# A change to a kernel

A Trainium2 kernel in raw Bass for eight cores. Each change is traced through the code before it is run; then its result is given, and at the end why.

## The inputs

From the reference program:

~~~python
kernel_name = 'mk_hybrid_d1_jaxref_r8_ad1b65'
~~~

The reference program's inputs, by name, type and shape, before any split over the cores:

~~~text
L0_attn_a_x: float32 [4, 1024, 128]
L0_attn_a_w_qkv: float32 [384, 128]
L0_attn_a_b_qkv: float32 [384]
L0_attn_a_w_o: float32 [128, 128]
L0_attn_a_b_o: float32 [128]
L0_attn_b_Wq: float32 [128, 128]
L0_attn_b_bq: float32 [128]
L0_attn_b_Wk: float32 [128, 128]
L0_attn_b_bk: float32 [128]
L0_attn_b_Wv: float32 [128, 128]
L0_attn_b_bv: float32 [128]
L0_attn_b_Wo: float32 [128, 128]
L0_attn_b_bo: float32 [128]
L0_ffn_Wg: float32 [8, 128]
L0_ffn_W1: float32 [8, 352, 128]
L0_ffn_W2: float32 [8, 352, 128]
L0_ffn_W3: float32 [8, 128, 352]
~~~

## The kernel

This version passes the check below. Parts that the changes do not touch are left out, as marked.

~~~python
from contextlib import ExitStack
import concourse.bass as bass
from concourse import mybir
F32 = mybir.dt.float32
F32R = mybir.dt.float32r
I32 = mybir.dt.int32
U32 = mybir.dt.uint32
ALU = mybir.AluOpType
ACT = mybir.ActivationFunctionType
AX_X = mybir.AxisListType.X
CORES = 8
P = 128
B, N, D = 4, 1024, 128
# ... lines 14 to 16 left out
E, HID, TOP = 8, 352, 2
# ... lines 18 to 21 left out
CT = 4
CHUNK = CT * P
HID_PARTS = -(-HID // P)
HID_PAD = HID_PARTS * P
ROUND = 1.5 * 2.0 ** 30
assert P == 128
def slots(tiles):
    return TOP * tiles + E - 1
MAX_SLOTS = slots(TILES)
EVEN_SLOTS = MAX_SLOTS + MAX_SLOTS % 2
HID_RING = 3
GH = 4
GROUPS = NB // GH
STRIP = P // GH
# ... lines 36 to 42 left out
    def sb(self, name, shape, dt=F32):
        return self.ctx.enter_context(self.nc.sbuf_tensor(name, shape, dt))
    def sem(self, name):
        return self.ctx.enter_context(self.nc.semaphore(name))
PACKS = {
    "pack_first": (("ident", (P,)), ("wkv_a", (2 * D,)), ("bkv_a", (2 * D,))),
    "pack_fold": (("wq_a", (D,)), ("wo_a", (D,)), ("bq_a", (P,)), ("bo_a", (D,)), ("head_mask", (P,))),
    "pack_r": (("wg", (E,)), ("iota", (E,)), ("before", (P,)), ("ones", (P,)), ("minus_iota", (P,)), ("slot_code", (EVEN_SLOTS,)),
# ... lines 51 to 54 left out
def size(shape):
    n = 1
    for count in shape:
        n *= count
    return n
class Pack:
# ... lines 61 to 63 left out
    def __getitem__(self, name):
        at = 0
        for other, shape in PACKS[self.name]:
            if other == name:
                part = self.all[:, at:at + size(shape)]
# ... lines 69 to 73 left out
            at += size(shape)
        raise KeyError(name)
class Steps:
    def __init__(self, eng, sem):
        self.eng, self.sem, self.n = eng, sem, 0
    def did(self, ins):
        ins.then_inc(self.sem, 1)
        self.n += 1
        return self.n
    def wait(self, n):
        self.eng.wait_ge(self.sem, n)
# ... lines 85 to 87 left out
    def sb(self, name, shape, dt=F32):
        return self.ctx.enter_context(self.nc.sbuf_tensor(f"{self.tag}_{name}", shape, dt))
    def psum(self, name, shape):
        return self.ctx.enter_context(self.nc.psum_tensor(f"{self.tag}_{name}", shape, F32))
    def sem(self, name):
        return self.c.sem(f"{self.tag}_{name}")
def keep_warm(nc, dst, src, count):
    for _ in range(count):
        nc.tensor.matmul(dst, src[:, 0:P], src, start=True, stop=True)
class Norm:
# ... lines 98 to 108 left out
    def sums(self, own, tiles):
        for t in tiles:
            own.did(self.nc.vector.bn_stats(self.stats[:, t, :], self.c.x[:, t, :]))
    def variances(self, own, tiles):
        nc = self.nc
        own.wait(own.n)
        for t in tiles:
            done = own.did(nc.vector.bn_aggr(self.moments[:, t, :], self.stats[:, t, :]))
        own.wait(done)
        at = slice(tiles[0], tiles[-1] + 1)
        nc.vector.tensor_scalar(self.std[:, at], self.moments[:, at, 1], EPS, None, ALU.add).then_inc(self.var_ready, 1)
    def root_by_pool(self, pool, tiles, count):
        at = slice(tiles[0], tiles[-1] + 1)
        pool.wait_ge(self.var_ready, count)
        self.nc.gpsimd.tensor_tensor(self.std[:, at], self.std[:, at], self.c.minus_half[:, at], ALU.pow).then_inc(self.std_ready, 1)
    def root(self, act, tiles, count):
        at = slice(tiles[0], tiles[-1] + 1)
        act.wait_ge(self.var_ready, count)
        self.nc.scalar.activation(self.std[:, at], self.std[:, at], ACT.Sqrt).then_inc(self.std_ready, 1)
    def invert(self, dve, own, tiles, count):
        at = slice(tiles[0], tiles[-1] + 1)
        dve.wait_ge(self.std_ready, count)
        if self.by_pool:
            return
        own.wait(own.did(self.nc.vector.reciprocal(self.std[:, at], self.std[:, at])))
    def invert_for_scalar(self, dve, own, tiles, count, ready):
        at = slice(tiles[0], tiles[-1] + 1)
        self.invert(dve, own, tiles, count)
        self.nc.vector.scalar_tensor_tensor(out=self.shift[:, at], in0=self.moments[:, at, 0], scalar=-1.0, in1=self.std[:, at],
                                            op0=ALU.mult, op1=ALU.mult).then_inc(ready, 1)
# ... lines 139 to 141 left out
    def apply(self, dst, t):
        return self.nc.vector.tensor_scalar(dst, self.c.x[:, t, :], self.moments[:, t, 0:1], self.std[:, t:t + 1],
                                            ALU.subtract, ALU.mult)
class Padded:
    BY_VECTOR, BY_SCALAR = (0, 1), (2, 3)
    def __init__(self, nc, c, ctx):
        self.nc, self.c = nc, c
        def sb(name, shape, dt=F32):
            return ctx.enter_context(nc.sbuf_tensor(name, shape, dt))
        self.k_pad = [[sb(f"k_pad{u}_{h}", [P, N], F32R) for h in range(GH)] for u in range(2)]
        self.v_all = sb("v_all", [P, TILES, NB, STRIP])
        self.hid = [sb(f"hid{u}", [P, HID_PAD]) for u in range(HID_RING)]
    def zero(self, done):
        for hid in self.hid:
            self.nc.gpsimd.memset(hid[:, HID:], 0.0).then_inc(done, 1)
        for pads in self.k_pad:
            for pad in pads:
                self.nc.gpsimd.memset(pad[:].bitcast(F32), 0.0).then_inc(done, 1)
        half = TILES // 2
        for a in (0, half):
            self.nc.gpsimd.memset(self.v_all[:, a:a + half], 0.0).then_inc(done, 1)
def attention_a(nc, c, io, padded, norm, next_norm):
    HALVES = ((0, CT), (CT, TILES))
    with ExitStack() as ctx:
# ... lines 166 to 170 left out
        xnt = s.sb("xnt", [P, N])
# ... lines 172 to 176 left out
        warm = s.sb("warm", [P, CHUNK])
        rooted = s.sb("rooted", [P, 1])
        p_t = [s.psum(f"p_t{u}", [P, CHUNK]) for u in range(2)]
        p_kv = [s.psum(f"p_kv{n}", [P, 512]) for n in range(2)]
        p_fold = s.psum("p_fold", [P, 4, D])
        p_y = [s.psum(f"p_y{u}", [P, CT, D]) for u in range(2)]
# ... lines 183 to 188 left out
        xt_ready = s.sem("xt_ready")
# ... lines 190 to 199 left out
        y_ready = s.sem("y_ready")
# ... lines 201 to 207 left out
        def _(sp):
# ... lines 209 to 212 left out
            sp.dma_start(c.pack_r.all[:], io["pack_r"]).then_inc(later_in, 16)
            for e in range(0, E, E // 4):
                at = slice(e, e + E // 4)
                sp.dma_start(c.w_in[:, at], io["w_in"][:, at]).then_inc(later_in, 16)
            for e in range(0, E, E // 2):
                at = slice(e, e + E // 2)
                sp.dma_start(c.w_out[:, at], io["w_out"][:, at]).then_inc(later_in, 16)
# ... lines 220 to 226 left out
        def _(act):
            act.wait_ge(warmed, 1)
            nc.scalar.activation(rooted[:], warm[:, 0:1], ACT.Sqrt)
            for u, (lo, hi) in enumerate(HALVES):
                norm.root(act, range(lo, hi), u + 1)
            for u, (lo, hi) in enumerate(HALVES):
                act.wait_ge(xt_ready, u + 1)
                nc.scalar.activation(xnt[:, lo * P:hi * P], p_t[u][:], ACT.Copy).then_inc(xnt_ready, 1)
            act.wait_ge(vkwo_ready, 1)
            nc.scalar.activation(vk_wo[:], p_fold[:, 1], ACT.Copy).then_inc(vkwo_copied, 1)
            act.wait_ge(fold_ready, 1)
            nc.scalar.activation(fold[:], p_fold[:, 2], ACT.Copy).then_inc(fold_copied, 1)
# ... lines 239 to 244 left out
        def _(dve):
            own = Steps(dve, own_step)
            nc.vector.memset(warm[:], 1.0).then_inc(warmed, 1)
            for u, (lo, hi) in enumerate(HALVES):
                dve.wait_ge(x_in[u], 16)
                norm.statistics(own, range(lo, hi))
            for u, (lo, hi) in enumerate(HALVES):
                norm.invert(dve, own, range(lo, hi), u + 1)
                for t in range(lo, hi):
                    last = norm.apply(xn[:, t, :], t)
                last.then_inc(xn_ready, 1)
            dve.wait_ge(first_here, 16)
            for n in range(TILES):
                dve.wait_ge(kv_ready, n + 1)
                if n >= 4:
                    dve.wait_ge(vk_ready, n - 3)
                nc.vector.tensor_tensor(kv[n % 4][:], p_kv[n % 2][:, 0:2 * D], bkv, ALU.add).then_inc(kv_copied, 1)
            dve.wait_ge(fold_here, 16)
            dve.wait_ge(vk_ready, TILES)
            nc.vector.tensor_tensor(vk[:], p_fold[:, 0], mask, ALU.mult).then_inc(vk_masked, 1)
            dve.wait_ge(fold_copied, 1)
            nc.vector.tensor_tensor(bias[:], p_fold[:, 3], bo, ALU.add).then_inc(biased, 1)
            dve.wait_ge(biased, 1)
            for u, (lo, hi) in enumerate(HALVES):
                own.did(nc.vector.tensor_tensor(c.x[:, lo:hi, :], c.x[:, lo:hi, :],
                                                bias[:].unsqueeze(1).broadcast_to([P, CT, D]), ALU.add))
            for u, (lo, hi) in enumerate(HALVES):
                dve.wait_ge(y_ready, u + 1)
                own.wait(own.n)
                nc.vector.tensor_tensor(c.x[:, lo:hi, :], c.x[:, lo:hi, :], p_y[u][:], ALU.add).then_inc(x_done, 1)
                if u:
                    next_norm.invert_for_scalar(dve, own, range(0, CT), 1, next_inverted)
                dve.wait_ge(x_done, u + 1)
                next_norm.statistics(own, range(lo, hi))
        @block.tensor
        def _(pe):
            def vk_of(n):
                pe.wait_ge(kv_copied, n + 1)
                nc.tensor.matmul(p_fold[:, 0], kv[n % 4][:, D:2 * D], kv[n % 4][:, 0:D],
                                 start=n == 0, stop=n == TILES - 1).then_inc(vk_ready, 1)
            pe.wait_ge(warmed, 1)
            keep_warm(nc, p_y[0][:].rearrange("p t d -> p (t d)"), warm[:], WARM_FIRST)
            pe.wait_ge(first_here, 16)
            for u, (lo, hi) in enumerate(HALVES):
                pe.wait_ge(xn_ready, u + 1)
                for t in range(lo, hi):
                    last = nc.tensor.transpose(p_t[u][:, (t - lo) * P:(t - lo + 1) * P], xn[:, t, :], c.ident)
                last.then_inc(xt_ready, 1)
            for n in range(TILES):
                pe.wait_ge(xnt_ready, n // CT + 1)
                if n >= 2:
                    pe.wait_ge(kv_copied, n - 1)
                nc.tensor.matmul(p_kv[n % 2][:, 0:2 * D], xnt[:, n * P:(n + 1) * P], wkv,
                                 start=True, stop=True).then_inc(kv_ready, 1)
                if n >= 1:
                    vk_of(n - 1)
            vk_of(TILES - 1)
            pe.wait_ge(fold_here, 16)
            pe.wait_ge(vk_masked, 1)
            nc.tensor.matmul(p_fold[:, 1], vk[:], wo, start=True, stop=True).then_inc(vkwo_ready, 1)
            pe.wait_ge(vkwo_copied, 1)
            nc.tensor.matmul(p_fold[:, 2], wq, vk_wo[:], start=True, stop=True)
            nc.tensor.matmul(p_fold[:, 3], bq, vk_wo[:], start=True, stop=True).then_inc(fold_ready, 1)
            pe.wait_ge(fold_copied, 1)
            for u, (lo, hi) in enumerate(HALVES):
                for t in range(lo, hi):
                    last = nc.tensor.matmul(p_y[u][:, t - lo, :], xnt[:, t * P:(t + 1) * P], fold[:], start=True, stop=True)
                last.then_inc(y_ready, 1)
            keep_warm(nc, p_t[0][:], xnt[:, 0:CHUNK], WARM_LAST)
def feed_forward(nc, c, padded, tag, T, norm, next_norm=None, out=None):
    S = slots(T)
    ROWS = TOP * T * P
    HALF = T // 2
    HALVES = ((0, HALF), (HALF, T))
# ... lines 319 to 325 stand in the diff
        first = T == TILES
        rows = c.pack_r["rows1" if first else "rows2"]
        spare = c.pack_r["spare"][:, 0:S + S % 2]
        x_rows, y_rows = c.x_rows[0:T * P, :], c.y_rows
        x_table = x_rows.rearrange("(p t) d -> p t d", t=T)
        y_table = y_rows[0:ROWS, :].rearrange("(k p t) d -> p k t d", k=TOP, t=T)
        xnt = s.sb("xnt", [P, T * P])
        best = s.sb("best", [P, T, 8])
# ... lines 334 to 340 stand in the diff
        bases = s.sb("bases", [P, E + 1])
        place_of = s.sb("place_of", [P, T, E])
        placed = s.sb("placed", [P, T, TOP, E])
        place = s.sb("place", [P, T, TOP])
        code = s.sb("code", [P, T, TOP])
        minus_low = s.sb("minus_low", [P, T, TOP])
        unused = s.sb("unused", [P, CODES])
        in_slot = s.sb("in_slot", [P, ITEMS, CODES])
        slot_value = s.sb("slot_value", [P, ITEMS, CODES], F32R)
        at_row = s.sb("at_row", [P, ITEMS, P], F32R)
        y_index = s.sb("y_index", [P, CODES], I32)
        x_index = s.sb("x_index", [P, CODES], I32)
        ended = s.sb("ended", [1, S, E - 1])
# ... lines 354 to 368 stand in the diff
        xnt_copied = sem("xnt_copied")
        scores_ready = sem("scores_ready")
        consts_ready = sem("consts_ready")
        chosen_ready = sem("chosen_ready")
        rank_ready = sem("rank_ready")
        item_ready = sem("item_ready")
        table_ready = sem("table_ready")
        index_ready = sem("index_ready")
# ... lines 377 to 390 stand in the diff
        y_here = [sem(f"y_here{u}") for u in range(2)]
# ... lines 392 to 397 stand in the diff
            for u, (lo, hi) in enumerate(HALVES):
                if u:
                    sp.wait_ge(xn_ready, HALF)
                sp.dma_start(x_table[:, lo:hi], c.xn[:, lo:hi, :]).then_inc(x_stored, 16)
            sp.wait_ge(scattered, 16 * S)
            for u, (lo, hi) in enumerate(HALVES):
                sp.dma_start(y_in[u][:], y_table[:, :, lo:hi, :]).then_inc(y_here[u], 16)
            if out is not None:
                for u, (lo, hi) in enumerate(HALVES):
                    sp.wait_ge(x_added, (u + 1) * HALF)
                    sp.dma_start(out[:, lo:hi, :], c.x[:, lo:hi, :]).then_inc(stored, 16)
                sp.wait_ge(stored, 32)
        @block.gpsimd
        def _(pool):
            def gather(j):
                nc.gpsimd.indirect_dma_start(x_slot[:, j, :], None, x_rows,
                                             bass.IndirectOffsetOnAxis(ap=x_index[:, j:j + 1].bitcast(U32), axis=0)).then_inc(gathered[j % len(gathered)], 16)
            def scatter(j):
                pool.wait_ge(y_copied, j + 1)
                nc.gpsimd.indirect_dma_start(y_rows, bass.IndirectOffsetOnAxis(ap=y_index[:, j:j + 1].bitcast(U32), axis=0),
                                             y_slot[:, j, :], None).then_inc(scattered, 16)
            pool.wait_ge(x_stored, 32)
            pool.wait_ge(index_ready, 1)
            for j in range(AHEAD):
                gather(j)
            for j in range(S):
                if j + AHEAD < S:
                    gather(j + AHEAD)
                scatter(j)
        @block.scalar
        def _(act):
            nc.scalar.activation(before[:], c.pack_r["before"], ACT.Copy).then_inc(consts_ready, 1)
            nc.scalar.activation(ones[:], c.pack_r["ones"], ACT.Copy).then_inc(consts_ready, 1)
            for u, (lo, hi) in enumerate(HALVES):
# ... lines 432 to 454 stand in the diff
                    next_norm.root(act, range(lo, hi), u + 1)
                    if u == 0:
                        for t in range(lo, hi):
                            if t == lo:
                                act.wait_ge(next_shifted, 1)
                            next_norm.apply_by_scalar(c.xn[:, t, :], t)
        @block.vector
        def _(dve):
            own = Steps(dve, own_step)
            def then(ins):
# ... lines 465 to 470 stand in the diff
            for u, (lo, hi) in enumerate(HALVES):
                score = p_score[u][:, 0:HALF * E].rearrange("p (t e) -> p t e", t=HALF)
                dve.wait_ge(scores_ready, u + 1)
                for t in range(lo, hi):
                    last = own.did(nc.vector.max(best[:, t, :], score[:, t - lo, :]))
                own.wait(last)
                for t in range(lo, hi):
                    own.did(nc.vector.max_index(best_at[:, t, :], best[:, t, :], score[:, t - lo, :]))
            own.wait(own.n)
# ... lines 480 to 488 stand in the diff
            then(nc.vector.tensor_tensor(placed[:], onehot[:], place_of[:].unsqueeze(2).broadcast_to([P, T, TOP, E]), ALU.mult))
            then(nc.vector.tensor_reduce(place[:], placed[:], axis=AX_X, op=ALU.add))
            then(nc.vector.tensor_scalar(code[:], place[:], -(P - 1) / 2.0, ROUND, ALU.add, ALU.add))
            then(nc.vector.scalar_tensor_tensor(out=minus_low[:], in0=code[:], scalar=-ROUND, in1=place[:], op0=ALU.add, op1=ALU.subtract))
            items = code[:].rearrange("p t k -> p (t k)")
            then(nc.vector.tensor_tensor(in_slot[:], c.pack_r["slot_code"][:, 0:CODES].unsqueeze(1).broadcast_to([P, ITEMS, CODES]),
                                         items.unsqueeze(2).broadcast_to([P, ITEMS, CODES]), ALU.is_equal))
            own.did(nc.vector.tensor_tensor(
# ... lines 497 to 504 stand in the diff
            nc.vector.tensor_scalar(x_index[:], y_index[:], T * P - 1, None, ALU.bitwise_and).then_inc(index_ready, 1)
            then(nc.vector.tensor_tensor(ended[:], bases[0:1, 1:E].unsqueeze(1).broadcast_to([1, S, E - 1]),
# ... lines 507 to 523 stand in the diff
                    if k:
                        own.wait(own.n)
                    for t in range(lo, hi):
                        done = nc.vector.scalar_tensor_tensor(out=c.x[:, t, :], in0=y_in[u][:, k, t - lo, :], scalar=best[:, t, k:k + 1],
                                                              in1=c.x[:, t, :], op0=ALU.mult, op1=ALU.add)
                        if k:
                            done.then_inc(x_added, 1)
                        else:
                            own.did(done)
                if next_norm is not None:
                    if u:
                        next_norm.invert_for_scalar(dve, own, range(0, HALF), 1, next_shifted)
                    dve.wait_ge(x_added, (u + 1) * HALF)
                    next_norm.statistics(own, range(lo, hi))
# ... lines 538 to 544 stand in the diff
                        pe.wait_ge(xn_ready, t - lo + 1)
                    last = nc.tensor.transpose(p_xnt[u][:, (t - lo) * P:(t - lo + 1) * P], c.xn[:, t, :], c.ident)
                last.then_inc(xnt_ready, 1)
            for u, (lo, hi) in enumerate(HALVES):
                pe.wait_ge(xnt_copied, u + 1)
                for t in range(lo, hi):
                    last = nc.tensor.matmul(p_score[u][:, (t - lo) * E:(t - lo + 1) * E], xnt[:, t * P:(t + 1) * P], c.pack_r["wg"],
                                            start=True, stop=True)
                last.then_inc(scores_ready, 1)
# ... lines 554 to 604 stand in the diff
    UT = 2
    UQ = UT * P
    UNITS = GROUPS * OWN_TILES // UT
    HALF = N // 2
    PAIR = HALF // UQ
    PAIRS = TILES // PAIR
    SLOTS = GH * PAIRS
    LEAD = 7
    TWICE_AT = (1, 3, 5, 7, 9, 11)
    RING = 3
    O_COPY_AT, O_T_AT, O_AT = 2, 4, 5
    PASS_1 = {(0, i): [LEAD + i] for i in range(SLOTS - LEAD + 1)}
    behind = SLOTS + 1
    for step in range(1, UNITS):
        for i in range(SLOTS):
            through = min(behind + 1 + int(i in TWICE_AT), step * SLOTS + i + 1 + LEAD, UNITS * SLOTS)
            PASS_1[step, i] = list(range(behind, through))
            behind = through
    MAX_AT = [next(i for i in range(SLOTS) if (step + 1) * SLOTS - 1 in PASS_1[step, i]) for step in range(UNITS)]
    MAX_T_AT = [at + (1 if step == 0 else 3) for step, at in enumerate(MAX_AT)]
    ADD_MAX_AT = [at + (1 if step == 0 else 4) for step, at in enumerate(MAX_AT)]
    OUT_T_AT, OUT_COPY_AT, OUT_AT, OUT_ADD_AT = 8, 9, 11, 12
    assert UT * GH * 2 == SLOTS and RING * 2 < 8
    with ExitStack() as ctx:
        s = Stage(nc, c, ctx, tag)
        sem = s.sem
        whole = [s.sb(f"whole{u}", [P, HALF]) for u in range(2)]
        xn = c.xn
        xnt = [s.sb(f"xnt{u}", [P, HALF]) for u in range(2)]
        q_st = [s.sb(f"q_st{g}", [P, OWN], F32R) for g in range(GROUPS)]
        k_st = [s.sb(f"k_st{u}", [P, N], F32R) for u in range(2)]
        k_pad, v_all = padded.k_pad, padded.v_all
        low = [s.sb(f"low{n}", [P, HALF], F32R) for n in range(2)]
        bias = s.sb("bias", [P, D])
        row_max = [s.sb(f"row_max{u}", [P, UT, GH, 2]) for u in range(2)]
        unit_max = s.sb("unit_max", [P, UT, GH])
        neg_max = [s.sb(f"neg_max{u}", [P, UT, GH, STRIP]) for u in range(2)]
        prob = [s.sb(f"prob{n}", [P, PAIR, UQ]) for n in range(2 * GH)]
        o_t = [s.sb(f"o_t{u}", [P, UQ]) for u in range(2)]
        inv_den = s.sb("inv_den", [P, UT, GH])
        o_nat = s.sb("o_nat", [P, OWN_TILES, D])
        o_nat_t = [s.sb(f"o_nat_t{u}", [P, UQ]) for u in range(2)]
        bank = [s.psum(f"bank{n}", [P, HALF]) for n in range(8)]
        p_s, p_e, p_o, p_m = bank[0:RING], bank[RING:2 * RING], bank[6], bank[7]
        exp_warm = s.sb("exp_warm", [P, 1])
        WARM_LAST = 2
        LAST_UNIT = (UNITS - 1) * SLOTS
        E_LAST = [p_e[(LAST_UNIT + n) % RING] for n in range(RING)] + [p_s[1], p_s[2]]
        def e_bank(n):
            return p_e[n % RING] if n < LAST_UNIT else E_LAST[(n - LAST_UNIT) % len(E_LAST)]
        def e_before(n):
            i = n - LAST_UNIT
            if i < RING:
                return n - RING + 1
            return n - len(E_LAST) + 1 if i >= len(E_LAST) else 0
        own_step = sem("own_step")
        neg_zeroed = sem("neg_zeroed")
        ones_ready = sem("ones_ready")
        xn_ready = sem("xn_ready")
        xt_ready = sem("xt_ready")
        xnt_ready = sem("xnt_ready")
# ... lines 666 to 691 left out
        y_ready = sem("y_ready")
# ... lines 693 to 695 left out
        FREE = [bank[n] for n in (5, 6, 3, 4)]
# ... lines 697 to 700 left out
        def late(step, slot, after=0):
            return [n for n, (at, first) in LATE.items() if at * SLOTS + first == step * SLOTS + slot - after]
        def proj_bank(n):
            if n < FIRST:
                return (bank[5], bank[6], p_m)[n]
# ... lines 706 to 715 left out
        def strip(h):
            return slice(STRIP * h, STRIP * (h + 1))
        def alone(h, half):
            for heads, done in ((padded.BY_VECTOR, vector_alone), (padded.BY_SCALAR, scalar_alone)):
                if h in heads:
                    return done, half * len(heads) + heads.index(h) + 1
        def own_strip(h, half):
            at = slice(half * HALF, (half + 1) * HALF)
            return k_pad[0][h][strip(h), at], k_st[0][strip(h), at].bitcast(F32)
# ... lines 725 to 738 left out
        def _(pool):
# ... lines 740 to 742 left out
            for n in range(FIRST, len(PROJ)):
# ... lines 744 to 751 left out
                nc.gpsimd.tensor_tensor(stack_of(n), whole[n % 2][:], low[n % 2][:].bitcast(F32),
                                        ALU.subtract).then_inc(pool_stack_ready, 1)
                if n == len(PROJ) - 1:
                    own = c.x[:, 0:OWN_TILES, :]
                    pool.wait_ge(bias_copied, 1)
                    nc.gpsimd.tensor_tensor(own, own, bias[:].unsqueeze(1).broadcast_to([P, OWN_TILES, D]),
                                            ALU.add).then_inc(biased, 1)
# ... lines 759 to 761 left out
        def _(act):
            def copy_xt(u):
                act.wait_ge(xt_ready, u + 1)
                nc.scalar.activation(xnt[u][:], bank[3 + u][:], ACT.Copy).then_inc(xnt_ready, 1)
            def alone_of(half):
                act.wait_ge(stack_ready, 2 + half)
                for h in padded.BY_SCALAR:
                    dst, src = own_strip(h, half)
                    nc.scalar.activation(dst, src, ACT.Copy).then_inc(scalar_alone, 1)
            def low_of(n):
# ... lines 772 to 778 left out
                nc.scalar.activation(low[n % 2][:], proj_bank(n)[:], ACT.Identity, bias=low_bias, scale=low_rows).then_inc(low_ready, 1)
# ... lines 780 to 783 left out
            def copy_v(u):
                act.wait_ge(v_ready, u + 1)
                act.wait_ge(ones_ready, 1)
                nc.scalar.activation(v_all[:, u * CT:(u + 1) * CT, :, 0:DB],
                                     bank[3 + u][:].rearrange("p (t h d) -> p t h d", t=CT, h=NB), ACT.Copy).then_inc(v_copied, 1)
# ... lines 789 to 794 left out
            def copy_o(n):
# ... lines 796 to 798 left out
                nc.scalar.activation(o_t[n % 2][:], p_o[:, 0:UQ], ACT.Copy).then_inc(o_copied, 1)
            def copy_nat_t(n, src):
                act.wait_ge(nat_t_ready, n + 1)
                nc.scalar.activation(o_nat_t[n][:], src[:, 0:UQ], ACT.Copy).then_inc(nat_t_copied, 1)
            for u in range(2):
                copy_xt(u)
# ... lines 805 to 811 left out
            nc.scalar.activation(exp_warm[:], c.ident[:, 0:1], ACT.Exp)
# ... lines 813 to 829 left out
        def _(dve):
            own = Steps(dve, own_step)
            def stack(n):
# ... lines 833 to 835 left out
                nc.vector.scalar_tensor_tensor(out=stack_of(n), in0=proj_bank(n)[:], scalar=by_row, in1=low[n % 2][:].bitcast(F32),
                                               op0=ALU.add, op1=ALU.subtract).then_inc(stack_ready, 1)
# ... lines 838 to 845 left out
            def negate_max(u):
                rows = neg_max[u % 2]
                dve.wait_ge(max_done, (u + 1) * SLOTS)
                own.did(nc.vector.tensor_tensor(unit_max[:], row_max[u % 2][:, :, :, 0], row_max[u % 2][:, :, :, 1], ALU.max))
                own.wait(own.n)
                own.did(nc.vector.tensor_scalar(rows[:, :, :, MAX_ROW].bitcast(F32R), unit_max[:], -1.0, None, ALU.mult))
                own.wait(own.n)
                nc.vector.scalar_tensor_tensor(out=rows[:, :, :, MAX_ROW + 1].bitcast(F32R), in0=unit_max[:], scalar=-1.0,
                                               in1=rows[:, :, :, MAX_ROW], op0=ALU.mult, op1=ALU.subtract).then_inc(m_ready, 1)
            def add_max(u):
                g, at = unit(u)
                dve.wait_ge(mt_ready, u + 1)
                queries = q_st[g][:, at:at + UQ]
                nc.vector.tensor_tensor(queries, p_m[:, 0:UQ], queries.bitcast(F32), ALU.add).then_inc(qm_ready, 1)
            def scale_output(u):
                g, at = unit(u)
                dve.wait_ge(ot_ready, u + 1)
                heads = p_m[:, 0:UQ].rearrange("p (t h r) -> p t h r", t=UT, h=GH)
                own.did(nc.vector.reciprocal(inv_den[:], heads[:, :, :, DB]))
                own.wait(own.n)
                dst = o_nat[:, at // P:at // P + UT, g * GH * DB:(g + 1) * GH * DB].rearrange("p t (h d) -> p t h d", h=GH)
                nc.vector.tensor_tensor(dst, heads[:, :, :, 0:DB], inv_den[:].unsqueeze(3).broadcast_to([P, UT, GH, DB]),
                                        ALU.mult).then_inc(o_done, 1)
            def add_y(n, src):
                dve.wait_ge(y_ready, n + 1)
                tiles = range(n * UT, (n + 1) * UT)
                at = slice(tiles[0], tiles[-1] + 1)
                nc.vector.tensor_tensor(c.x[:, at, :], c.x[:, at, :], src[:, 0:UQ].rearrange("p (t d) -> p t d", t=UT),
                                        ALU.add).then_inc(x_added, 1)
# ... lines 875 to 877 left out
            for t in range(CT, TILES):
                last = norm.apply(xn[:, t, :], t)
            last.then_inc(xn_ready, 1)
# ... lines 881 to 890 left out
            nc.vector.tensor_tensor(bias[:], p_m[:, 0:D], c.pack_b["bo_b"], ALU.add).then_inc(bias_copied, 1)
# ... lines 892 to 910 left out
        def _(pe):
            def transposes(u):
                if u:
                    pe.wait_ge(xn_ready, 1)
                for t in range(CT):
                    last = nc.tensor.transpose(bank[3 + u][:, t * P:(t + 1) * P], xn[:, u * CT + t, :], c.ident)
                last.then_inc(xt_ready, 1)
            def project(n):
# ... lines 919 to 935 left out
                nc.tensor.matmul(proj_bank(n)[:], w[:, g, :], xnt[half][:], start=True, stop=True).then_inc(proj_ready, 1)
            def values(u):
                pe.wait_ge(xnt_ready, u + 1)
                for t in range(CT):
                    last = nc.tensor.matmul(bank[3 + u][:, t * P:(t + 1) * P], xnt[u][:, t * P:(t + 1) * P], c.pack_b["wv_b"],
                                            start=True, stop=True)
                last.then_inc(v_ready, 1)
# ... lines 943 to 945 left out
            def scores(n):
                u, t, h, half = tile_of(n)
                g, at = unit(u)
# ... lines 949 to 955 left out
                nc.tensor.matmul(p_s[n % RING][:], q_st[g][:, at + t * P:at + (t + 1) * P],
                                 k_pad[g % 2][h][:, half * HALF:(half + 1) * HALF], start=True, stop=True).then_inc(s_ready, 1)
            def transpose_max(u):
                pe.wait_ge(m_ready, u + 1)
                pe.wait_ge(bias_copied, 1)
                passed = [n for n, at in LATE.items() if at < (u, MAX_T_AT[u])]
                if passed:
                    pe.wait_ge(whole_ready, max(passed) - FIRST + 1)
                for t in range(UT):
                    last = nc.tensor.transpose(p_m[:, t * P:(t + 1) * P], neg_max[u % 2][:, t].rearrange("p h r -> p (h r)"), c.ident)
                last.then_inc(mt_ready, 1)
            def scores_t(n):
                u, i = n // SLOTS, n % SLOTS
                g, at = unit(u)
# ... lines 970 to 976 left out
                for a in range(PAIR):
                    first = (pair * PAIR + a) * P
                    last = nc.tensor.matmul(e_bank(n)[:, a * UQ:(a + 1) * UQ], k_pad[g % 2][h][:, first:first + P],
                                            q_st[g][:, at:at + UQ], start=True, stop=True)
                last.then_inc(st_ready, 1)
            def output(u, pair):
# ... lines 983 to 986 left out
                for a in range(PAIR):
                    blk = pair * PAIR + a
                    for h in range(GH):
                        last = nc.tensor.matmul(p_o[STRIP * h:STRIP * (h + 1), 0:UQ], v_all[:, blk, g * GH + h, :],
                                                prob[pair % 2 * GH + h][:, a, :], start=blk == 0, stop=blk == TILES - 1)
                last.then_inc(pv_done, 1)
            def transpose_output(u):
# ... lines 994 to 997 left out
                pe.wait_ge(whole_ready, max(n for n, at in LATE.items() if at < (u + 2, O_T_AT)) - FIRST + 1)
                for t in range(UT):
                    last = nc.tensor.transpose(p_m[:, t * P:(t + 1) * P], o_t[u % 2][:, t * P:(t + 1) * P], c.ident)
                last.then_inc(ot_ready, 1)
            def transpose_nat(n, dst):
                pe.wait_ge(o_done, UNITS - 1 + n)
                for t in range(UT):
                    last = nc.tensor.transpose(dst[:, t * P:(t + 1) * P], o_nat[:, n * UT + t, :], c.ident)
                last.then_inc(nat_t_ready, 1)
            def project_out(n, dst):
                pe.wait_ge(nat_t_copied, n + 1)
                for t in range(UT):
                    last = nc.tensor.matmul(dst[:, t * D:(t + 1) * D], o_nat_t[n][:, t * P:(t + 1) * P], c.pack_b["wo_b"],
                                            start=True, stop=True)
                last.then_inc(y_ready, 1)
# ... lines 1013 to 1046 left out
            keep_warm(nc, p_e[0][:], q_st[0][:], WARM_LAST)
            transpose_output(UNITS - 1)
            keep_warm(nc, p_e[0][:], q_st[0][:], WARM_LAST)
            transpose_nat(1, p_s[2])
            keep_warm(nc, p_e[0][:], q_st[0][:], WARM_LAST)
            project_out(1, p_s[0])
            keep_warm(nc, p_e[0][:], q_st[0][:], 2 * WARM_LAST)
def program(nc, io, out):
    with ExitStack() as ctx:
# ... lines 1056 to 1059 left out
        c.pack_first, c.pack_fold, c.pack_r, c.pack_b = (Pack(ctx, nc, name) for name in PACKS)
        c.ident, c.iota = c.pack_first["ident"], c.pack_r["iota"]
        c.w_in, c.w_out = c.sb("w_in", [P, E, 2, HID]), c.sb("w_out", [P, E, HID_PARTS, D])
# ... lines 1063 to 1071 left out
def layouts(a):
# ... lines 1073 to 1075 left out
    wo_a = g["L0_attn_a_w_o"].T.reshape(NA, D // NA, D).transpose(1, 0, 2).reshape(D, D)
    w_in = np.stack([g["L0_ffn_W1"].transpose(2, 0, 1), g["L0_ffn_W2"].transpose(2, 0, 1)], 2)
    w_out = np.zeros((E, HID_PAD, D), np.float32)
    w_out[:, :HID] = g["L0_ffn_W3"].transpose(0, 2, 1)
    w_out = w_out.reshape(E, HID_PARTS, P, D).transpose(2, 0, 1, 3)
# ... lines 1081 to 1087 left out
    for keys, (name, low) in enumerate((("q", Q_LOW), ("k", K_LOW))):
# ... lines 1089 to 1093 left out
        rows = slice(low * DB, (low + 1) * DB)
# ... lines 1095 to 1097 left out
    shared = {
        "wkv_a": w_qkv[D:].T, "wq_a": w_qkv[:D], "wo_a": wo_a,
        "bkv_a": np.broadcast_to(b_qkv[D:], (P, 2 * D)), "bq_a": np.broadcast_to(b_qkv[:D, None], (D, P)),
        "bo_a": np.broadcast_to(g["L0_attn_a_b_o"], (P, D)),
        "head_mask": (np.arange(P)[:, None] % NA == np.arange(P)[None, :] % NA).astype(np.float32),
        "ident": np.eye(P, dtype=np.float32),
# ... lines 1104 to 1107 left out
        "bv_b": np.broadcast_to(g["L0_attn_b_bv"][:, None], (D, P)),
        "wo_b": g["L0_attn_b_Wo"],
        "bo_b": np.broadcast_to(g["L0_attn_b_bo"], (P, D)),
        "wg": g["L0_ffn_Wg"].T,
        "w_in": w_in, "w_out": w_out,
        "iota": np.broadcast_to(np.arange(E, dtype=np.float32), (P, E)),
        "before": (token[:, None] < token[None, :]).astype(np.float32),
        "ones": np.ones((P, P), np.float32),
        "minus_iota": np.broadcast_to(-token, (P, P)),
        "slot_code": np.broadcast_to((ROUND + P * np.arange(EVEN_SLOTS)).astype(np.float32), (P, EVEN_SLOTS)),
        "slot_at": np.broadcast_to((P * np.arange(MAX_SLOTS)).astype(np.float32), (P, MAX_SLOTS)),
# ... lines 1119 to 1125 left out
    for core in range(CORES):
# ... lines 1127 to 1144 left out
~~~

## The check

Each version is built for the chip and then run in the instruction-level simulator with its race detector on. The run must end, and the outputs must be finite and agree with the reference within bounds. A version can fail by a data race, a semaphore race, a deadlock, NaN or inf, wrong values, a read of memory that it has not written, or a refusal by the build. The simulator fills memory that was never written with NaN and refuses most reads of bytes that still belong to an earlier tile.

## Change 1, to the kernel above

~~~diff
--- before.py
+++ after.py
@@ -319,7 +319,11 @@
     ITEMS = T * TOP
     CODES = S + S % 2
     AHEAD = 6
-    WARM_RANK, WARM_TABLE, WARM_GATHER = 2, 2, 3
+    WARM_RANK, WARM_TABLE, WARM_GATHER = 1, 1, 3
+    PITCH = T + 2
+    GROUP = 4
+    XT_LEAD, HID_LAG, DOWN_LAG = 2, 2, 4
+    STEPS = range(-XT_LEAD, S + DOWN_LAG)
     with ExitStack() as ctx:
         s = Stage(nc, c, ctx, tag)
         sem = s.sem
@@ -334,7 +338,9 @@
         best_at = s.sb("best_at", [P, T, 8], U32)
         best_atf = s.sb("best_atf", [P, T, TOP])
         onehot = s.sb("onehot", [P, T, TOP, E])
-        chosen = s.sb("chosen", [P, T, E], F32R)
+        chosen = s.sb("chosen", [P, E, PITCH], F32R)
+        running = s.sb("running", [P, E, PITCH], F32R)
+        keep = s.sb("keep", [P, E, PITCH])
         before, ones = s.sb("before", [P, P], F32R), s.sb("ones", [P, P], F32R)
         padded_count = s.sb("padded_count", [P, E + 1])
         minus_round = s.sb("minus_round", [P, E + 1])
@@ -354,15 +360,14 @@
         experts_over = s.sb("experts_over", [1, S])
         expert = s.sb("expert", [1, S], I32)
         x_slot = s.sb("x_slot", [P, S, D])
-        xt = [s.sb(f"xt{u}", [P, P]) for u in range(2)]
         hid = padded.hid
-        hid_t = [s.sb(f"hid_t{u}", [P, HID_PAD]) for u in range(2)]
+        turned = [s.sb(f"turned{u}", [P, HID_PAD + P]) for u in range(3)]
         y_slot = s.sb("y_slot", [P, S, D])
         y_in = [s.sb(f"y_in{u}", [P, TOP, HALF, D]) for u in range(2)]
         silu_warm = s.sb("silu_warm", [P, 1])
         bank = [s.psum(f"bank{n}", [P, 512]) for n in range(8)]
         p_xnt, p_score, p_rank, p_table = bank[0:2], bank[2:4], bank[4], bank[5]
-        p_gate, p_up, p_hid, p_x, p_y = bank[0:2], bank[2:4], bank[4:6], bank[6], bank[7]
+        p_gate, p_up, p_turn, p_y = bank[0:2], bank[2:4], bank[4:6], bank[6:8]
         own_step = sem("own_step")
         xn_ready = sem("xn_ready")
         xnt_ready = sem("xnt_ready")
@@ -377,14 +382,11 @@
         expert_ready = sem("expert_ready")
         x_stored = sem("x_stored")
         gathered = [sem(f"gathered{u}") for u in range(AHEAD + 2)]
-        xt_ready = sem("xt_ready")
-        xt_copied = sem("xt_copied")
-        gate_ready = sem("gate_ready")
-        up_ready = sem("up_ready")
+        both_ready = sem("both_ready")
         silu_done = sem("silu_done")
         mult_done = sem("mult_done")
-        hid_t_ready = sem("hid_t_ready")
-        hid_t_copied = sem("hid_t_copied")
+        turn_ready = sem("turn_ready")
+        turn_copied = sem("turn_copied")
         y_ready = sem("y_ready")
         y_copied = sem("y_copied")
         scattered = sem("scattered")
@@ -392,6 +394,11 @@
         x_added = sem("x_added")
         next_shifted = sem("next_shifted")
         stored = sem("stored")
+        def turns(j):
+            hidden, x = 0 <= j - HID_LAG < S, 0 <= j + XT_LEAD < S
+            return hidden, x
+        def turned_at(j):
+            return j + XT_LEAD + 1
         block = ctx.enter_context(nc.Block())
         @block.sync
         def _(sp):
@@ -432,23 +439,14 @@
                 act.wait_ge(xnt_ready, u + 1)
                 nc.scalar.activation(xnt[:, lo * P:hi * P], p_xnt[u][:, 0:HALF * P], ACT.Copy).then_inc(xnt_copied, 1)
             nc.scalar.activation(silu_warm[:], c.ident[:, 0:1], ACT.Silu)
-            def copy_xt(j):
-                act.wait_ge(xt_ready, j + 1)
-                if j >= 2:
-                    act.wait_ge(up_ready, j - 1)
-                nc.scalar.activation(xt[j % 2][:], p_x[:, 0:P], ACT.Copy).then_inc(xt_copied, 1)
-            copy_xt(0)
-            for j in range(S + 2):
-                if j < S:
-                    act.wait_ge(gate_ready, j + 1)
-                    if j >= HID_RING:
-                        act.wait_ge(hid_t_ready, j - HID_RING + 1)
+            for j in STEPS:
+                if 0 <= j < S:
+                    act.wait_ge(both_ready, j + 1)
                     nc.scalar.activation(hid[j % HID_RING][:, 0:HID], p_gate[j % 2][:, 0:HID], ACT.Silu).then_inc(silu_done, 1)
-                if j + 1 < S:
-                    copy_xt(j + 1)
-                if j >= 2:
-                    act.wait_ge(y_ready, j - 1)
-                    nc.scalar.activation(y_slot[:, j - 2, :], p_y[:, 0:D], ACT.Copy).then_inc(y_copied, 1)
+                done = j - DOWN_LAG
+                if done >= 0:
+                    act.wait_ge(y_ready, done + 1)
+                    nc.scalar.activation(y_slot[:, done, :], p_y[done % 2][:, 0:D], ACT.Copy).then_inc(y_copied, 1)
             if next_norm is not None:
                 nc.scalar.activation(silu_warm[:], c.ident[:, 0:1], ACT.Sqrt)
                 for u, (lo, hi) in enumerate(HALVES):
@@ -465,6 +463,10 @@
                 own.wait(own.did(ins))
             own.did(nc.vector.memset(minus_round[:], -ROUND))
             own.did(nc.vector.memset(padded_count[:, 0:1], ROUND))
+            own.did(nc.vector.memset(chosen[:].bitcast(F32), 0.0))
+            ones_set = own.did(nc.vector.memset(keep[:], 1.0))
+            own.wait(ones_set)
+            own.did(nc.vector.memset(keep[:, :, 0:1], 0.0))
             norm.invert(dve, own, range(HALF, T), 2)
             for t in range(HALF, T):
                 norm.apply(c.xn[:, t, :], t).then_inc(xn_ready, 1)
@@ -480,9 +482,11 @@
             then(nc.vector.tensor_copy(best_atf[:], best_at[:, :, 0:TOP]))
             then(nc.vector.tensor_tensor(onehot[:], c.iota.unsqueeze(1).unsqueeze(1).broadcast_to([P, T, TOP, E]),
                                          best_atf[:].unsqueeze(3).broadcast_to([P, T, TOP, E]), ALU.is_equal))
-            nc.vector.tensor_tensor(chosen[:], onehot[:, :, 0, :], onehot[:, :, 1, :], ALU.add).then_inc(chosen_ready, 1)
+            then(nc.vector.tensor_tensor(chosen[:, :, 1:T + 1].rearrange("p e t -> p t e"), onehot[:, :, 0, :], onehot[:, :, 1, :], ALU.add))
+            nc.vector.tensor_tensor_scan(running[:].rearrange("p e t -> p (e t)"), keep[:].rearrange("p e t -> p (e t)"),
+                                         chosen[:].bitcast(F32).rearrange("p e t -> p (e t)"), 0.0, ALU.mult, ALU.add).then_inc(chosen_ready, 1)
             dve.wait_ge(rank_ready, 1)
-            rank = p_rank[:, 0:(T + 1) * E].rearrange("p (t e) -> p t e", e=E)
+            rank = p_rank[:, 0:E * PITCH].rearrange("p (e t) -> p t e", e=E)
             then(nc.vector.tensor_scalar(padded_count[:, 1:], rank[:, T, :], (P - 1) / 2.0, ROUND, ALU.add, ALU.add))
             then(nc.vector.tensor_tensor_scan(bases[:], padded_count[:], minus_round[:], 0.0, ALU.add, ALU.add))
             then(nc.vector.tensor_tensor(place_of[:], rank[:, 0:T, :], bases[:, 0:E].unsqueeze(1).broadcast_to([P, T, E]), ALU.add))
@@ -497,8 +501,9 @@
                 slot_value[:], in_slot[:], rows.rearrange("p t k -> p (t k)").unsqueeze(2).broadcast_to([P, ITEMS, CODES]), ALU.mult))
             own.wait(own.n)
             low = minus_low[:].rearrange("p t k -> p (t k)")
-            for n in range(ITEMS):
-                nc.vector.tensor_scalar(at_row[:, n, :], c.pack_r["minus_iota"], low[:, n:n + 1], None, ALU.is_equal).then_inc(item_ready, 1)
+            for n in range(0, ITEMS, GROUP):
+                nc.vector.tensor_tensor(at_row[:, n:n + GROUP, :], c.pack_r["minus_iota"].unsqueeze(1).broadcast_to([P, GROUP, P]),
+                                        low[:, n:n + GROUP].unsqueeze(2).broadcast_to([P, GROUP, P]), ALU.is_equal).then_inc(item_ready, 1)
             dve.wait_ge(table_ready, 1)
             then(nc.vector.scalar_tensor_tensor(out=unused[:], in0=p_table[:, 0:CODES], scalar=0.0, in1=spare, op0=ALU.is_equal, op1=ALU.mult))
             then(nc.vector.scalar_tensor_tensor(out=y_index[:], in0=p_table[:, 0:CODES], scalar=-1.0, in1=unused[:], op0=ALU.add, op1=ALU.add))
@@ -507,17 +512,16 @@
                                          c.pack_r["slot_at"][0:1, 0:S].unsqueeze(2).broadcast_to([1, S, E - 1]), ALU.is_le))
             then(nc.vector.tensor_reduce(experts_over[:], ended[:], axis=AX_X, op=ALU.add))
             nc.vector.tensor_copy(expert[:], experts_over[:]).then_inc(expert_ready, 1)
-            for j in range(S + 1):
-                if j < S:
+            for j in STEPS:
+                if 0 <= j < S:
                     dve.wait_ge(silu_done, j + 1)
-                    dve.wait_ge(up_ready, j + 1)
                     h = hid[j % HID_RING][:, 0:HID]
                     nc.vector.tensor_tensor(h, h, p_up[j % 2][:, 0:HID], ALU.mult).then_inc(mult_done, 1)
-                if j >= 1:
-                    dve.wait_ge(hid_t_ready, j)
-                    if j >= 3:
-                        dve.wait_ge(y_ready, j - 2)
-                    nc.vector.tensor_copy(hid_t[(j - 1) % 2][:], p_hid[(j - 1) % 2][:, 0:HID_PAD]).then_inc(hid_t_copied, 1)
+                hidden, x = turns(j)
+                if hidden or x:
+                    dve.wait_ge(turn_ready, turned_at(j))
+                    at = slice(0 if hidden else HID_PAD, HID_PAD + P if x else HID_PAD)
+                    nc.vector.tensor_copy(turned[j % 3][:, at], p_turn[j % 2][:, at]).then_inc(turn_copied, 1)
             for u, (lo, hi) in enumerate(HALVES):
                 dve.wait_ge(y_here[u], 16)
                 for k in range(TOP):
@@ -538,7 +542,7 @@
         @block.tensor
         def _(pe):
             def warm(count):
-                keep_warm(nc, p_y[:], xnt[:, 0:CHUNK], count)
+                keep_warm(nc, p_y[1][:], xnt[:, 0:CHUNK], count)
             for u, (lo, hi) in enumerate(HALVES):
                 for t in range(lo, hi):
                     if u:
@@ -554,51 +558,50 @@
             warm(WARM_RANK)
             pe.wait_ge(consts_ready, 2)
             pe.wait_ge(chosen_ready, 1)
-            for back in range(1, T + 1):
-                nc.tensor.matmul(p_rank[:, back * E:(T + 1) * E], ones[:], chosen[:, 0:T + 1 - back, :].rearrange("p t e -> p (t e)"),
-                                 start=back == 1, stop=False, skip_group_check=True)
-            nc.tensor.matmul(p_rank[:, 0:T * E], before[:], chosen[:].rearrange("p t e -> p (t e)"),
+            nc.tensor.matmul(p_rank[:, 0:E * PITCH], ones[:], running[:].rearrange("p e t -> p (e t)"),
+                             start=True, stop=False, skip_group_check=True)
+            nc.tensor.matmul(p_rank[:, 0:E * PITCH].rearrange("p (e t) -> p e t", e=E)[:, :, 0:T], before[:], chosen[:, :, 1:T + 1],
                              start=False, stop=True, skip_group_check=True).then_inc(rank_ready, 1)
             warm(WARM_TABLE)
             for n in range(ITEMS):
-                pe.wait_ge(item_ready, n + 1)
+                if n % GROUP == 0:
+                    pe.wait_ge(item_ready, n // GROUP + 1)
                 last = nc.tensor.matmul(p_table[:, 0:CODES], at_row[:, n, :], slot_value[:, n, :], start=n == 0, stop=n == ITEMS - 1)
             last.then_inc(table_ready, 1)
             warm(WARM_GATHER)
-            def transpose_x(j):
-                pe.wait_ge(gathered[j % len(gathered)], 16 * (j // len(gathered) + 1))
-                if j:
-                    pe.wait_ge(xt_copied, j)
-                nc.tensor.transpose(p_x[:, 0:P], x_slot[:, j, :], c.ident).then_inc(xt_ready, 1)
-            transpose_x(0)
             pe.wait_ge(expert_ready, 1)
             experts = {}
-            for j in range(S + 2):
-                if j < S:
-                    e = pe.value_load(expert[0:1, j:j + 1], min_val=0, max_val=E - 1)
-                    experts[j] = e
-                    pe.wait_ge(xt_copied, j + 1)
-                    for n, (bank_of, ready, freed) in enumerate(((p_gate, gate_ready, silu_done), (p_up, up_ready, mult_done))):
-                        if j >= 2:
-                            pe.wait_ge(freed, j - 1)
-                        nc.tensor.matmul(bank_of[j % 2][:, 0:HID], xt[j % 2][:],
-                                         c.w_in[:, bass.ds(e, 1), n, :].rearrange("p a h -> p (a h)"), start=True, stop=True).then_inc(ready, 1)
-                if 1 <= j <= S:
-                    pe.wait_ge(mult_done, j)
-                    if j >= 3:
-                        pe.wait_ge(hid_t_copied, j - 2)
+            for j in STEPS:
+                if 0 <= j < S:
+                    experts[j] = pe.value_load(expert[0:1, j:j + 1], min_val=0, max_val=E - 1)
+                    pe.wait_ge(turn_copied, turned_at(j - XT_LEAD))
+                    for n, bank_of in enumerate((p_gate, p_up)):
+                        if j >= 2 and n == 0:
+                            pe.wait_ge(mult_done, j - 1)
+                        last = nc.tensor.matmul(bank_of[j % 2][:, 0:HID], turned[(j - XT_LEAD) % 3][:, HID_PAD:],
+                                                c.w_in[:, bass.ds(experts[j], 1), n, :].rearrange("p a h -> p (a h)"), start=True, stop=True)
+                    last.then_inc(both_ready, 1)
+                hidden, x = turns(j)
+                if hidden:
+                    pe.wait_ge(mult_done, j - HID_LAG + 1)
+                    if j >= S:
+                        pe.wait_ge(turn_copied, turned_at(j - 2))
                     for n in range(HID_PARTS):
-                        last = nc.tensor.transpose(p_hid[(j - 1) % 2][:, n * P:(n + 1) * P], hid[(j - 1) % HID_RING][:, n * P:(n + 1) * P], c.ident)
-                    last.then_inc(hid_t_ready, 1)
-                if j + 1 < S:
-                    transpose_x(j + 1)
-                if j >= 2:
-                    pe.wait_ge(hid_t_copied, j - 1)
-                    if j >= 3:
-                        pe.wait_ge(y_copied, j - 2)
+                        last = nc.tensor.transpose(p_turn[j % 2][:, n * P:(n + 1) * P], hid[(j - HID_LAG) % HID_RING][:, n * P:(n + 1) * P], c.ident)
+                if x:
+                    nxt = j + XT_LEAD
+                    pe.wait_ge(gathered[nxt % len(gathered)], 16 * (nxt // len(gathered) + 1))
+                    last = nc.tensor.transpose(p_turn[j % 2][:, HID_PAD:HID_PAD + P], x_slot[:, nxt, :], c.ident)
+                if hidden or x:
+                    last.then_inc(turn_ready, 1)
+                done = j - DOWN_LAG
+                if done >= 0:
+                    pe.wait_ge(turn_copied, turned_at(done + HID_LAG))
+                    if done >= 2:
+                        pe.wait_ge(y_copied, done - 1)
                     for n in range(HID_PARTS):
-                        last = nc.tensor.matmul(p_y[:, 0:D], hid_t[j % 2][:, n * P:(n + 1) * P],
-                                                c.w_out[:, bass.ds(experts[j - 2], 1), n, :].rearrange("p a d -> p (a d)"),
+                        last = nc.tensor.matmul(p_y[done % 2][:, 0:D], turned[(done + HID_LAG) % 3][:, n * P:(n + 1) * P],
+                                                c.w_out[:, bass.ds(experts[done], 1), n, :].rearrange("p a d -> p (a d)"),
                                                 start=n == 0, stop=n == HID_PARTS - 1)
                     last.then_inc(y_ready, 1)
 def softmax_attention(nc, c, tag, norm, next_norm, padded):
~~~

### Trace

1. Hunks in order.
- Constants: `WARM_RANK`/`WARM_TABLE` become 1; `PITCH`, `GROUP`, leads, lags and `STEPS` are new.
- `chosen` becomes [P, E, PITCH]; `running` and `keep` are new.
- `xt` and `hid_t` merge into three `turned` buffers; banks 4 and 5 become `p_turn`, banks 6 and 7 `p_y`.
- `both_ready`, `turn_ready` and `turn_copied` replace six semaphores.
- `turns` and `turned_at` are added.
- Scalar loop: merged waits, no `copy_xt`.
- Vector: three memsets, a scan, a new rank view, grouped `at_row`, one combined copy per step.
- Tensor: warm target, two rank matmuls, grouped item waits, a new slot loop.

2. Shapes. `HID_PARTS` is 3 and `HID_PAD` 384, so `turned` has 512 columns, and `HID_PAD:HID_PAD + P` ends exactly at 512, the end of a 2 KiB bank. T is 8 in the first call: S = 2·8+7 = 23, ITEMS 16. For four tiles S = 15 and ITEMS 8. Both ITEMS values divide by `GROUP`. Growth in SBUF is 6144−4096 bytes for `turned` plus about 700 for the rank buffers; the known large buffers (about 110 KiB persistent, about 60 KiB in this stage) leave a wide margin under 208 KiB.

3. Are the memsets ordered? `chosen` is zeroed, then `keep` set to 1, then `own.wait(ones_set)` covers both, then `keep[:, :, 0:1]` is zeroed. The scan reads `keep` much later, after `then(...)` calls that wait for the full `own.n`. The write of `chosen[:, :, 1:T + 1]` is itself in a `then`, so the scan does not read stale words, which is the same-engine hazard that the Trainium skill's VectorE page warns of. The first memset precedes that write by several full waits. Columns 0 and T+1 stay zero and are initialised.

4. Is the rank the same number? The scan computes keep·state + chosen. For one expert with T=8, index 0 gives 0, index 1 gives c0, index 2 gives c0+c1, index 8 gives the total, index 9 repeats it. The flattened run restarts at the next expert because `keep` is 0 there. The ones matmul yields at index t the counts of all earlier tiles, and at T the total. The old code's `back` loop put chosen tiles 0..t−1 into column t: the same. `before` with `chosen[:, :, 1:T + 1]` adds tile t at index t for t in 0..T−1. The new view `"p (e t) -> p t e"` reads `rank[:, T, :]` as totals.

5. Accumulation bits. The first matmul has `start=True` over columns 0 to 79, setting bits on all of them. The second, `start=False`, touches a strided subset and adds. The zero-region rule of the Trainium skill's PSUM page is kept: one `start` in the bank. PE reads `running` and `chosen` after `chosen_ready`, incremented by the scan, which came after the waited `chosen` write.

6. Operand legality. `running` is an F32R output of the scan and `chosen` an F32R output of the add, so each F32R matmul operand has an F32R writer; zero columns come from a bitcast memset of an exact value. Counts up to 8 are exact. The moving operand starts one element (4 bytes) into each row, element aligned; its inner run is T, even, and output rows start at multiples of 10 or 6 elements. The Trainium skill gives element alignment as the start rule; it does not say whether float32r asks for more. A builder refusal here is the one thing not provable from print.

7. Grouped `at_row`: n = 0, 4, 8, 12 increment `item_ready` to 4. PE waits at n=0 for 1, n=4 for 2, n=12 for 4. Both inputs broadcast to [P, 4, P]. `low` was completed by `own.wait(own.n)`. The values are those of the old scalar comparison.

8. First trips of PE. `pe.wait_ge(expert_ready, 1)` now precedes everything. At j=−2 the target is `p_turn[0]` = bank 4, once `p_rank`; at j=−1, bank 5, once `p_table`. DVE reads of both were waited through `then` before `expert_ready`. Step −2 transposes x 0, `turn_ready`=1; step −1 transposes x 1, `turn_ready`=2. `turned_at(-2)`=1 agrees. DVE copies columns 384:512 into `turned[1]`, then `turned[2]`. At j=0 PE waits `turn_copied`≥1 and reads `turned[(-2) % 3]`=`turned[1]`: right buffer. The same wait frees bank 4 for x 2.

9. Middle trip j=10. PE waits `turn_copied`≥11 (step 8), `mult_done`≥9 (item 8, last user of gate/up bank 0; DVE waited on `silu_done` for it, so ACT's gate read is over too). Matmuls read `turned[2]`; step 8 wrote `turned[8 % 3]`=2. Then `mult_done`≥9 lets hid of item 8, `hid[2]`, be transposed to bank 4, with x 12 beside it. Down: done=6, `turned_at(8)`=11, buffer `turned[2]`, whose hidden part of step 8 holds item 6. Correct. Bank `p_y[0]` waits `y_copied`≥5, item 4.

10. Can DVE overwrite `turned[2]` too early? The next writer is step 11, after `turn_ready`=14, incremented by PE's step-11 transpose, issued after step 10's down matmuls. The TensorE page states that matmuls complete in program order, so this increment covers those reads. The last copy of step 8 is older still, and PE's `turn_copied` waits order it.

11. The removed `hid_t_ready` wait in ACT. Silu of item 10 writes `hid[1]`, last used by item 7, transposed at PE step 9. ACT waits `both_ready`≥11, incremented by step 10's up matmul after those transposes. PE had waited for item 7's multiply before transposing, so DVE's write is covered as well. The removed `up_ready` wait in DVE: `silu_done` follows ACT's wait on `both_ready`, carried by the last of gate and up. Closed through that chain.

12. Last trips, S=23. x is true to j=20, hidden for 2..24, so steps −2..24 have no gap and `turn_ready` ends at 27 = `turned_at(24)`. At j=23 and 24 no gate block runs; `if j >= S` waits `turned_at(21)`=24 and 25. Step 21 copies only 0:384, matching what PE wrote. Down at j=26: done=22, waits 27. ACT's final y wait is 23. All are reachable.

13. Deadlock through gathers? PE step j needs x j+2 before its down product for j−4. At j=4 it needs x 6, and pool issues `gather(6)` before `scatter(0)`. In general `gather(d+6)` follows scatter(d−1), which needs y of d−1, made at PE step d+3; it is needed at step d+4. Tight, without a cycle. `gathered` reuse by item n+8 follows y of item n+1, long after PE's wait for item n, so no wait is met by a foreign increment.

14. ACT/DVE cycle? DVE at j does its multiply, then waits for PE's step-j transposes, which need only item j−2's multiply. ACT at j needs gate/up of j, then y of j−4, whose bank needs y copy j−6. PE's own waits on ACT and DVE in the loop all point backward in step order. Warm matmuls write bank 7, which PE itself later restarts with `start=True`; bank 7 has no reader before that. The expert values live for five steps instead of three; all were already held in `experts`. How registers are allocated is not printed.

15. Weighing. No ordering, count or value fault appears. The riskiest new access is DVE's overwrite of `turned[j % 3]`, closed by `dve.wait_ge(turn_ready, turned_at(j))` with in-order matmul completion. Remaining doubt lies in the odd-start strided float32r operand and its possible refusal. The forecast is a pass.

Verdict before the run: it passes the check (chance of passing: 83 in 100).

### Result

The version passed the check. It also gave the right result on a Trainium2 chip.

## Why change 1 passed

A near version failed with a data race:

~~~text
PsumBankConflict: PSUM bank conflict (core 0): PE WRITE(f1_bank5) and the earlier DVE READ(f1_bank5) both use PSUM bank 5, partitions 0-31, and nothing orders them: the earlier instruction is DVE instruction #158 and engine PE is only synchronized with DVE instructions through #157.
Prior Instruction I-755 : DVE TensorCopy wait:S[f1_turn_ready]>=24 out=[dt.float32@f1_turned0_set:[[512, 128], [1, 384]]] in=[dt.float32@f1_bank5_set:[[512, 128], [1, 384]]]  update:S[f1_turn_copied]++1
[cut]
~~~

From that version to this one:

~~~diff
--- before.py
+++ after.py
@@ -585,4 +585,6 @@
                 if hidden:
                     pe.wait_ge(mult_done, j - HID_LAG + 1)
+                    if j >= S:
+                        pe.wait_ge(turn_copied, turned_at(j - 2))
                     for n in range(HID_PARTS):
                         last = nc.tensor.transpose(p_turn[j % 2][:, n * P:(n + 1) * P], hid[(j - HID_LAG) % HID_RING][:, n * P:(n + 1) * P], c.ident)
~~~

The tightest place is the tail of PE's use of `p_turn[j % 2]`. PE overwrites a bank that DVE copied two steps earlier. While `0 <= j < S`, the gate block's `pe.wait_ge(turn_copied, turned_at(j - XT_LEAD))` orders this. At j=23 and 24, with S=23, that block no longer runs, and `if j >= S:` / `pe.wait_ge(turn_copied, turned_at(j - 2))` replaces it with counts 24 and 25.

The near version lacks only those two lines. Its message names DVE #158, waiting `turn_ready`>=24, reading 384 columns of `f1_bank5` into `turned0`. That is step 21, since 21+3=24, 21%2=1 and 21%3=0. The PE write is step 23's hidden transposes, the only PE write to that bank after step 21. PE's remaining waits fall short: `mult_done`>=22 covers item 21's multiply, issued just before that copy (likely #157), and step 22's down product waits only for `turn_copied`>=23.

The deciding rule comes from the message and the Trainium skill's PSUM page: two engines' accesses to one bank and quadrant must be ordered. The near version on a chip: not run.

The trace in hindsight. The forecast was right. Step 12 decided it, with waits 24 and 25, but it checked only that they are reachable; it never said that they free the PSUM bank from DVE's copy. Step 8 saw that role for bank 4 at the start.

Step 14 is false in "which need only item j−2's multiply": PE's step-j transposes also need the `gathered` count for x j+2, and at j=23 and 24 `turn_copied` of 24 and 25.

Step 2's space estimate rested on left-out lines, and step 14 left register allocation open. The result settles both, with step 6's doubt about the strided float32r operand: the build accepted them, and the chip result was right.

To carry over. When a software-pipelined loop frees a PSUM bank through a wait inside a block that stops before the loop does, recount the drain trips and find which wait still covers the other engine's last read of each bank.
